# A change to a kernel

A Trainium2 kernel in raw Bass. Each change is traced through the code before it is run; then its result is given, and at the end why.

## The inputs

From the reference program:

~~~python
kernel_name = 'mk_metaformer_d1_conv_nchw128_r2_5d9802'
~~~

The reference program's inputs, by name, type and shape:

~~~text
x: float32 [4, 64, 32, 32]
L0_conv_wq: float32 [64, 64]
L0_conv_wk: float32 [64, 64]
L0_conv_wv: float32 [64, 64]
L0_conv_rel_x: float32 [4, 7]
L0_conv_rel_y: float32 [4, 7]
L0_ffn_ffn_w1: float32 [33, 19, 64, 256]
L0_ffn_ffn_b1: float32 [33, 19, 256]
L0_ffn_ffn_w2: float32 [33, 19, 256, 64]
L0_ffn_ffn_b2: float32 [33, 19, 64]
L0_ffn_wq: float32 [33, 19, 64, 64]
L0_ffn_wk: float32 [33, 19, 64, 64]
L0_ffn_wv: float32 [33, 19, 64, 64]
L0_ffn_wo: float32 [33, 19, 64, 64]
L0_ffn_attn_mask: bool [33, 19]
L0_ffn_ffn_mask: bool [33, 19]
~~~

## The kernel

This version passes the check below. Parts that the changes do not touch are left out, as marked.

~~~python
from contextlib import ExitStack
import concourse.bass as bass
from concourse import mybir
F32 = mybir.dt.float32
F32R = mybir.dt.float32r
I32 = mybir.dt.int32
U32 = mybir.dt.uint32
U8 = mybir.dt.uint8
ALU = mybir.AluOpType
ACT = mybir.ActivationFunctionType
X = mybir.AxisListType.X
P = 128
C = 64
HH, WW = 32, 32
NPOS = HH * WW
COLS = 2 * NPOS
KS, PAD = 7, 3
HP, WP = HH + 2 * PAD, WW + 2 * PAD
BR, BC = 8, 16
KR, KC = BR + KS - 1, BC + KS - 1
NKEY = KR * KC
NCH, CH = 3, 103
NPAIR = 16
XROW, YROW = 64, 96
TX, TY = 32 + KC - 1, 32 + KR - 1
NB, NOPS, HID = 33, 19, 256
NTILE = 16
NT = 2 * NTILE
NKC = NPOS // P
SCALE = float(C) ** -0.5
LN_C_EPS, LN_T_EPS = 1e-6, 1e-5
GBANK = (2, 6, 7, 6)
BBANK = (4, 5, 6, 7)
W2COLS = 2 * C + 2 + 1
def build(nc, x, w_qk, w_q, w_v, bias_tables, key_onehot, masks, ident, mean_mat, spread_mat, iotas,
          attn_mask, ffn_mask, attn_pack, ffn_w1, ffn_pack, out):
    with ExitStack() as ctx:
        def sb(name, shape, dt=F32):
            return ctx.enter_context(nc.sbuf_tensor(name, shape, dt))
        def sem(name):
            return ctx.enter_context(nc.semaphore(name))
        ps = ctx.enter_context(nc.psum_tensor("ps", [P, 8, 512], F32))
        eye = sb("eye", [P, P])
        mean_w = sb("mean_w", [P, P + 2 * 32])
        centre_w = sb("centre_w", [P, P])
        spread_w = sb("spread_w", [P, 2, P])
        idle_in = sb("idle_in", [P, 512])
        masks_xy = sb("masks_xy", [P, WW])
        wqk = sb("wqk", [P, P])
        wq_nat = sb("wq_nat", [C, C])
        wv_bd = sb("wv_bd", [P, P])
        rel_tab = sb("rel_tab", [C, TX + TY])
        tabs = sb("tabs", [P, (KC + KR) * 2 * 32])
        gx = tabs[:, 0:KC * 64].rearrange("p (s a r) -> p s a r", a=2, r=32)
        gy = tabs[:, KC * 64:(KC + KR) * 64].rearrange("p (s a r) -> p s a r", a=2, r=32)
        osum = tabs[:, 0:COLS]
        eps_c = sb("eps_c", [P, 2])
        ones_c = sb("ones_c", [P, 1])
        spare = sb("spare", [P, 1])
        x2 = sb("x2", [P, 2, HH, WW])
        xc = sb("xc", [P, COLS])
        sq = sb("sq", [P, COLS])
        h2 = sb("h2", [P, COLS])
        arena = sb("arena", [P, 2 * 2 * NKC * 512])
        n_q, n_k, n_v = 4 * NPOS, 4 * HP * WP, 2 * HP * WP
        q_aug = arena[:, 0:n_q].rearrange("p (a h w) -> p a h w", a=4, w=WW)
        k_aug = arena[:, n_q:n_q + n_k].rearrange("p (a h w) -> p a h w", a=4, w=WP)
        v_pad = arena[:, n_q + n_k:n_q + n_k + n_v].rearrange("p (a h w) -> p a h w", a=2, w=WP)
        prt = arena.rearrange("p (a b c q) -> p a b c q", a=2, b=2, c=NKC)
        q_st = sb("q_st", [P, 2, 2, BR * BC])
        v_st = sb("v_st", [P, 2, NCH * CH])
        v_key = sb("v_key", [P, 2, NCH, P])
        prob = sb("prob", [P, 2, 2, NCH * CH])
        prob_t = sb("prob_t", [P, 2, 2, NCH, P])
        negmax = sb("negmax", [P, 2, 2])
        rowsum = sb("rowsum", [P, 2, 2])
        rinv = sb("rinv", [P, 2, 2])
        masks8 = sb("masks8", [NOPS, 2, NB], U8)
        kinds = sb("kinds", [NOPS, 2, NB])
        iota = sb("iota", [NOPS, NB])
        ahead = sb("ahead", [NOPS, 2, 2 * NB])
        ahead_i = sb("ahead_i", [NOPS, NB + 1], I32)
        table = sb("table", [1, NOPS * (NB + 1)], I32)
        top8 = sb("top8", [1, 8])
        idx8 = sb("idx8", [1, 8], U32)
        wa = sb("wa", [C, 4, C])
        qk_bd = sb("qk_bd", [P, P])
        vo_bd = sb("vo_bd", [P, P])
        h_st = sb("h_st", [P, 2, 2, 2, NPOS], F32R)
        g_st = sb("g_st", [P, 2, 2, NPOS], F32R)
        h_f, g_f = h_st.bitcast(F32), g_st.bitcast(F32)
        vk = sb("vk", [P, 2, NKC, P])
        pr = sb("pr", [P, 2, NPOS])
        w1d = sb("w1d", [P, HID])
        w1_hi = sb("w1_hi", [P, HID], F32R)
        w1_st = sb("w1_st", [P, HID], F32R)
        w2p = sb("w2p", [P, W2COLS])
        hid = xc.rearrange("p (a b) -> p a b", a=4)
        hid2 = sq.rearrange("p (a b) -> p a b", a=4)
        next_steps = nc.dram_tensor("next_steps", (NOPS, NB + 1), I32, kind="Internal").ap()
        names = """x0_loaded x1_loaded eye_loaded w_loaded c_loaded m_loaded t_loaded tabs_zeroed mean_loaded s_loaded zeroed w_zeroed eps_set
            idle_set centre_ready centred centre_copied squared var_ready std_ready normed tab_ready tab_copied qk_ready q_copied
            k_copied v_ready v_copied bias_ready bias_added q_staged v_staged scores_ready
            negmax_ready exp_done rinv_ready probs_ready probs_turned pt_copied v_turned
            vk_copied pv_done mixed spread_ready row_turned dve_step op_max decided passed
            info_read section_done ffn_done table_ready table_spilled table_loaded
            inv_ready aw_loaded fw_loaded fold_ready fold_a fold_d g_ready g_high g_low
            vo_ready vo_copied s_ready s_negmax s_exp s_rinv s_prob s_turned s_pt s_pv
            a_stored w1_act w1_dve high_low_act high_low_dve hid_ready relu_act relu_dve
            hid_down z_ready summed stored""".split()
        S = {n: sem(n) for n in names}
        x_parts = [[x[2 * h + b2] for h in range(2)] for b2 in range(2)]
        o_parts = [[out[2 * h + b2].rearrange("c r w -> c (r w)") for h in range(2)] for b2 in range(2)]
        x2f = x2.rearrange("p a h w -> p (a h w)")
        block = ctx.enter_context(nc.Block())
        readers = 5
        def routing(eng):
            name = eng.engine.name
            op, entry, step, cur, last, stride, am, fm, n_att, n_ffn, event = (
                eng.alloc_register(f"{name}_{k}")
                for k in "op entry step cur last stride am fm n_att n_ffn event".split())
            for reg in (n_att, n_ffn, event, cur):
                eng.reg_mov(reg, 0)
            def sections():
                return eng.snap(n_att, min_val=0, max_val=NB) + eng.snap(n_ffn, min_val=0, max_val=NB)
            def load_next():
                eng.wait_ge(S["table_loaded"], 16)
                eng.wait_ge(S["decided"], sections() + 1)
                eng.sem_inc(S["passed"], 1)
                eng.load(op, idx8[0:1, 0:1])
                at = (eng.snap(op, min_val=0, max_val=NOPS - 1) * (NB + 1)
                      + eng.snap(cur, min_val=0, max_val=NB))
                eng.load(entry, table[0:1, bass.ds(at, 1)])
                eng.sem_inc(S["info_read"], 1)
                eng.reg_alu(step, entry, 2, op=ALU.arith_shift_right)
# ... lines 136 to 139 left out
            def run_event(attention, feed_forward):
                def section(mask, work, done):
                    with eng.If(eng.snap(mask, min_val=0, max_val=2) > 0):
                        work(eng.snap(n_att, min_val=0, max_val=NB),
                             eng.snap(n_ffn, min_val=0, max_val=NB),
                             eng.snap(event, min_val=0, max_val=NB),
                             eng.snap(eng.snap(step, min_val=0, max_val=NB - 1) * NOPS
                                      + eng.snap(op, min_val=0, max_val=NOPS - 1)))
                        eng.reg_add(done, done, 1)
                section(am, attention, n_att)
# ... lines 150 to 152 left out
            def run(attention, feed_forward):
                eng.reg_mov(last, step)
                with eng.Fori(step, NB, stride):
                    run_event(attention, feed_forward)
                    eng.reg_alu(stride, step, last, op=ALU.subtract)
                    eng.reg_mov(last, step)
            return load_next, run, sections
        @block.sync
        def _(sp):
# ... lines 162 to 174 left out
            for b in range(4):
                sp.dma_start(k_aug[C:P, b, :, :], key_onehot).then_inc(S["c_loaded"], 16)
            sp.wait_ge(S["table_ready"], 1)
            sp.dma_start(next_steps, ahead_i[:]).then_inc(S["table_spilled"], 16)
            sp.wait_ge(S["table_spilled"], 16)
            sp.dma_start(table[:], next_steps.rearrange("p n -> (p n)").unsqueeze(0)
                         ).then_inc(S["table_loaded"], 16)
            def attention(a, f, ev, row):
                sp.wait_ge(S["fold_d"], a + 1)
                sp.dma_start(wa[:], attn_pack[bass.ds(row, 1)].rearrange("o c k d -> (o c) k d")
                             ).then_inc(S["aw_loaded"], 16)
            def feed_forward(a, f, ev, row):
                sp.wait_ge(S["ffn_done"], f + 1)
                for h in range(2):
                    sp.dma_start(w1d[C * h:C * h + C, :],
                                 ffn_w1[bass.ds(row, 1)].rearrange("o c k -> (o c) k")
                                 ).then_inc(S["fw_loaded"], 16)
                sp.dma_start(w2p[:], ffn_pack[bass.ds(row, 1)].rearrange("o p k -> (o p) k")
                             ).then_inc(S["fw_loaded"], 16)
            load_next, run, sections = routing(sp)
            load_next()
            run(attention, feed_forward)
            base = sp.snap(4 * sp.snap(sections()))
            for j in range(4):
                sp.wait_ge(S["summed"], base + j + 1)
                sp.sem_inc(S["passed"], 1)
                for h in range(2):
                    sp.dma_start(o_parts[j // 2][h][:, (j % 2) * 512:(j % 2) * 512 + 512],
                                 osum[C * h:C * h + C, j * 512:j * 512 + 512]).then_inc(S["stored"], 16)
            sp.wait_ge(S["stored"], 16 * 8)
        @block.gpsimd
        def _(pool):
            nc.gpsimd.memset(ones_c[:], 1.0)
            nc.gpsimd.memset(wv_bd[:], 0.0).then_inc(S["w_zeroed"], 1)
            nc.gpsimd.memset(gx[:], 0.0)
            nc.gpsimd.memset(gy[:], 0.0).then_inc(S["tabs_zeroed"], 1)
            nc.gpsimd.memset(k_aug[0:C], 0.0)
            nc.gpsimd.memset(v_pad[:], 0.0)
            nc.gpsimd.memset(v_st[:], 0.0)
            nc.gpsimd.memset(prob[:], 0.0)
            nc.gpsimd.memset(qk_bd[:], 0.0)
            nc.gpsimd.memset(vo_bd[:], 0.0).then_inc(S["zeroed"], 1)
            def stage(b2, hb, xb, p, early=False):
                if early:
                    if xb == 0:
                        pool.wait_ge(S["q_copied"], 8)
                        pool.wait_ge(S["v_copied"], 4)
                    pool.wait_ge(S["bias_added"], 6 + 4 * xb)
                else:
                    pool.wait_ge(S["scores_ready"], p - 1)
                for h in range(2):
                    src = q_aug[:, bass.ds(2 * h + b2, 1), bass.ds(BR * hb, BR), BC * xb:BC * xb + BC]
                    ins = nc.gpsimd.tensor_tensor(
                        q_st[:, xb, h, :].rearrange("p (a r c) -> p a r c", a=1, c=BC), src,
                        ones_c[:].unsqueeze(2).unsqueeze(3).broadcast_to([P, 1, BR, BC]), ALU.mult)
                ins.then_inc(S["q_staged"], 1)
                if not early:
                    pool.wait_ge(S["v_turned"], p - 1)
                src = v_pad[:, bass.ds(b2, 1), bass.ds(BR * hb, KR), BC * xb:BC * xb + KC]
                nc.gpsimd.tensor_tensor(
                    v_st[:, xb, 0:NKEY].rearrange("p (a r c) -> p a r c", a=1, c=KC), src,
                    ones_c[:].unsqueeze(2).unsqueeze(3).broadcast_to([P, 1, KR, KC]), ALU.mult
                    ).then_inc(S["v_staged"], 1)
            for xb in range(2):
                stage(0, 0, xb, xb, early=True)
            pool.wait_ge(S["bias_added"], 12)
            for xb in range(2):
                stage(0, 1, xb, 2 + xb)
            pool.wait_ge(S["bias_added"], 16)
            with pool.Fori(2, 8) as r:
                b2 = pool.snap(r // 4)
                hb = pool.snap(r % 4)
                for xb in range(2):
                    stage(b2, hb, xb, 2 * r + xb)
            def add_up(j):
                s = slice(j * 512, j * 512 + 512)
                nc.gpsimd.tensor_tensor(osum[:, s], x2f[:, s], h2[:, s], ALU.add
                                        ).then_inc(S["summed"], 1)
            load_next, run, sections = routing(pool)
            load_next()
            for j in range(4):
                pool.wait_ge(S["normed"], 4 + j + 1)
                add_up(j)
            def attention(a, f, ev, row):
                for j in range(4):
                    pool.wait_ge(S["a_stored"], 4 * a + j + 1)
                    pool.sem_inc(S["passed"], 1)
                    add_up(j)
            def feed_forward(a, f, ev, row):
                for j in range(4):
                    pool.wait_ge(S["z_ready"], 4 * f + j + 1)
                    pool.sem_inc(S["passed"], 1)
                    add_up(j)
            run(attention, feed_forward)
        @block.tensor
        def _(pe):
            def centre(j):
                nc.tensor.matmul(ps[:, j, :], centre_w[:], x2f[:, j * 512:j * 512 + 512],
                                 start=True, stop=True).then_inc(S["centred"], 1)
            def variance(k, j):
                pe.wait_ge(S["squared"], 4 * k + j + 1)
                if j >= 2:
                    pe.wait_ge(S["normed"], 4 * k + j - 1)
                for s in range(4):
                    mm = nc.tensor.matmul(ps[32 * s:32 * s + 32, 4 + 2 * (j % 2), 0:P], mean_w[:, P:P + 32],
                                          sq[:, j * 512 + P * s:j * 512 + P * s + P], start=True, stop=True)
                mm.then_inc(S["var_ready"], 1)
            def spread(k, j):
                pe.wait_ge(S["inv_ready"], 4 * k + j + 1)
                for odd in range(2):
                    for r in range(2):
                        mm = nc.tensor.matmul(ps[:, 4 + 2 * (j % 2) + r, P * odd:P * odd + P],
                                              spread_w[C * r:C * r + C, odd, :],
                                              sq[C * r:C * r + C, j * 512:j * 512 + P], start=True, stop=True)
                mm.then_inc(S["spread_ready"], 1)
# ... lines 290 to 317 left out
            def queries_keys(j):
                pe.wait_ge(S["normed"], j + 1)
                for h in range(2):
                    if j >= 2:
                        pe.wait_ge(S["k_copied"], 2 * (j - 2) + h + 1)
                    nc.tensor.matmul(ps[:, 2 * (j % 2) + h, :], wqk[C * h:C * h + C, :],
                                     h2[C * h:C * h + C, j * 512:j * 512 + 512],
                                     start=True, stop=True).then_inc(S["qk_ready"], 1)
            def conv_values(j):
                pe.wait_ge(S["k_copied"], j + 5)
                nc.tensor.matmul(ps[:, j, :], wv_bd[:], h2[:, j * 512:j * 512 + 512],
                                 start=True, stop=True).then_inc(S["v_ready"], 1)
            h4 = h2.rearrange("p (a h w) -> p a h w", a=2, w=WW)
            def biases(k):
                for w in range(8 * k, 8 * k + 8):
                    cols = slice(w % 8 * 64, w % 8 * 64 + 64)
                    nc.tensor.matmul(ps[0:C, BBANK[k], cols],
                                     gx[:, (-w) % KC, :, :].rearrange("p a r -> p (a r)"),
                                     h4[:, :, :, w], start=True, stop=True)
                    mm = nc.tensor.matmul(ps[C:P, BBANK[k], cols],
                                          gy[:, (-w) % KR, :, :].rearrange("p a r -> p (a r)"),
                                          h4[:, :, w, :], start=True, stop=True)
                mm.then_inc(S["bias_ready"], 1)
            queries_keys(0)
            queries_keys(1)
            pe.wait_ge(S["normed"], 4)
            biases(0)
            biases(1)
            queries_keys(2)
            biases(2)
            queries_keys(3)
            biases(3)
            for j in range(4):
                conv_values(j)
            def scores(b2, hb, xb, p, early=False):
                pe.wait_ge(S["q_staged"], p + 1)
                if not early:
                    pe.wait_ge(S["exp_done"], p - 1)
                for h in range(2):
                    mm = nc.tensor.matmul(
                        ps[:, 2 * xb + h, 0:NKEY], q_st[:, xb, h, :],
                        k_aug[:, bass.ds(2 * h + b2, 1), bass.ds(BR * hb, KR), BC * xb:BC * xb + KC],
                        start=True, stop=True)
                mm.then_inc(S["scores_ready"], 1)
            def turn_values(pp, p, first=False):
                pe.wait_ge(S["v_staged"], p + 1)
                if not first:
                    pe.wait_ge(S["vk_copied"], p)
                for c in range(NCH):
                    mm = nc.tensor.transpose(ps[0:CH, 6, c * P:c * P + P],
                                             v_st[:, pp, c * CH:c * CH + CH], eye[:])
                mm.then_inc(S["v_turned"], 1)
            def turn_probs(pp, p, first=False):
                pe.wait_ge(S["probs_ready"], p + 1)
                if not first:
                    pe.wait_ge(S["pt_copied"], p)
                for h in range(2):
                    for c in range(NCH):
                        mm = nc.tensor.transpose(ps[0:CH, 4 + h, c * P:c * P + P],
                                                 prob[:, pp, h, c * CH:c * CH + CH], eye[:])
                mm.then_inc(S["probs_turned"], 1)
            def mix(pp, p, first=False):
                pe.wait_ge(S["pt_copied"], p + 1)
                pe.wait_ge(S["vk_copied"], p + 1)
                if not first:
                    pe.wait_ge(S["mixed"], p)
                for c in range(NCH):
                    for h in range(2):
                        mm = nc.tensor.matmul(ps[C * h:C * h + C, 7, 0:P],
                                              v_key[0:CH, pp, c, C * h:C * h + C],
                                              prob_t[0:CH, pp, h, c, :],
                                              start=(c == 0), stop=(c == NCH - 1))
                mm.then_inc(S["pv_done"], 1)
            pe.wait_ge(S["c_loaded"], 16 * 5)
            scores(0, 0, 0, 0, early=True)
            scores(0, 0, 1, 1, early=True)
            pe.wait_ge(S["bias_added"], 12)
            turn_probs(0, 0, first=True)
            pe.wait_ge(S["bias_added"], 16)
            turn_values(0, 0, first=True)
            def rest_of_first(b2, hb):
                scores(b2, hb, 0, 2)
                turn_values(1, 1)
                mix(0, 0, first=True)
                turn_probs(1, 1)
                scores(b2, hb, 1, 3)
                turn_values(0, 2)
                mix(1, 1)
            rest_of_first(0, 1)
            with pe.Fori(2, 8) as r:
                b2 = pe.snap(r // 4)
                hb = pe.snap(r % 4)
                for xb in range(2):
                    p = 2 * r + xb - 2
                    turn_probs(xb, p)
                    scores(b2, hb, xb, p + 2)
                    turn_values(1 - xb, p + 1)
                    mix(xb, p)
            def turn_row(bank, src=h2):
                nc.tensor.transpose(ps[0:1, bank, 0:P], src[:, 0:1], eye[:]).then_inc(S["row_turned"], 1)
            turn_probs(0, 14)
            turn_row(1, x2f)
            turn_values(1, 15)
            centre(0)
            mix(0, 14)
            turn_probs(1, 15)
            pe.wait_ge(S["decided"], 1)
            centre(1)
            centre(2)
            mix(1, 15)
            variance(1, 0)
            pe.wait_ge(S["mixed"], NPAIR)
            centre(3)
            variance(1, 1)
            spread(1, 0)
            spread(1, 1)
            variance(1, 2)
# ... lines 435 to 439 left out
            def attention(a, f, ev, row):
# ... lines 441 to 448 left out
                mm.then_inc(S["fold_ready"], 1)
                base = pe.snap(NT * a)
                parts = pe.snap(16 * pe.snap(a + f))
                def queries(b2, c):
                    if (b2, c) == (1, 1):
                        pe.wait_ge(S["g_low"], 8 * a + 4)
                    s0 = b2 * NPOS + c * 512
                    nc.tensor.matmul(ps[:, GBANK[2 * b2 + c], :], qk_bd[:], h2[:, s0:s0 + 512],
                                     start=True, stop=True).then_inc(S["g_ready"], 1)
                def values(b2, chunks, bank):
                    for i, c in enumerate(chunks):
                        s0 = b2 * NPOS + c * P
                        mm = nc.tensor.matmul(ps[:, bank + i // 4, (i % 4) * P:(i % 4) * P + P],
                                              h2[:, s0:s0 + P], vo_bd[:], start=True, stop=True)
                    mm.then_inc(S["vo_ready"], 1)
# ... lines 464 to 477 left out
                def tile_turn(n):
                    pe.wait_ge(S["s_prob"], base + n + 1)
                    if n == 0:
                        pe.wait_ge(S["vo_copied"], 3 * a + 1)
                    else:
                        pe.wait_ge(S["s_pt"], base + n)
                    for c in range(NKC):
                        mm = nc.tensor.transpose(ps[:, 4 + c // 4, (c % 4) * P:(c % 4) * P + P],
                                                 pr[:, n % 2, c * P:c * P + P], eye[:])
                    mm.then_inc(S["s_turned"], 1)
# ... lines 488 to 541 left out
            def feed_forward(a, f, ev, row):
                pe.wait_ge(S["normed"], 8)
                pe.wait_ge(S["w1_act"], f + 1)
                pe.wait_ge(S["w1_dve"], 2 * f + 2)
                parts = pe.snap(16 * pe.snap(a + f))
                def up(t):
                    b2, s0 = t // 2, t % 2 * 512
# ... lines 549 to 559 left out
                def down(t):
                    pe.wait_ge(S["relu_act"], 8 * f + 2 * t + 2)
                    pe.wait_ge(S["relu_dve"], 8 * f + 2 * t + 2)
                    src = hid if t % 2 == 0 else hid2
                    for c in range(2):
                        for h in range(2):
                            mm = nc.tensor.matmul(ps[C * h:C * h + C, 4 + t % 3, :],
                                                  w2p[:, c * C:c * C + C], src[:, 2 * h + c, :],
                                                  start=(c == 0), stop=(c == 1))
                    mm.then_inc(S["hid_down"], 1)
# ... lines 570 to 582 left out
        def _(act):
            def load_table(func):
                nc.scalar.activation(spare[:, 0:1], eps_c[:, 0:1], func)
            def square(k, j):
                act.wait_ge(S["centred"], 4 * k + j + 1)
                nc.scalar.activation(sq[:, j * 512:j * 512 + 512], ps[:, j, :],
                                     ACT.Square).then_inc(S["squared"], 1)
                nc.scalar.copy(xc[:, j * 512:j * 512 + 512], ps[:, j, :]).then_inc(S["centre_copied"], 1)
            def root(k, j):
                act.wait_ge(S["var_ready"], 4 * k + j + 1)
                nc.scalar.activation(sq[:, j * 512:j * 512 + P], ps[:, 4 + 2 * (j % 2), 0:P], ACT.Sqrt,
                                     bias=eps_c[:, k:k + 1]).then_inc(S["std_ready"], 1)
# ... lines 595 to 605 left out
            act.wait_ge(S["tab_ready"], 1)
            for h in range(2):
                for tab, at, n in ((gx, 0, KC), (gy, TX, KR)):
                    src = ps[C * h:C * h + C, 7, at:at + 1]
                    shifted = bass.AP(tensor=src.tensor, offset=src.offset,
                                      ap=[list(src.ap[0]), [1, n], [1, 32]])
                    nc.scalar.copy(tab[C * h:C * h + C, :, h, :], shifted
                                   ).then_inc(S["tab_copied"], 1)
            square(0, 0)
            square(0, 1)
            root(0, 0)
            square(0, 2)
            root(0, 1)
            square(0, 3)
            root(0, 2)
            root(0, 3)
            act.wait_ge(S["zeroed"], 1)
            for j in range(4):
                for h in range(2):
                    act.wait_ge(S["qk_ready"], 2 * j + h + 1)
                    r0 = 16 * (j % 2)
                    nc.scalar.copy(q_aug[0:C, 2 * h + j // 2, r0:r0 + 16, :],
                                   ps[0:C, 2 * (j % 2) + h, :].rearrange("p (r w) -> p r w", w=WW)
                                   ).then_inc(S["q_copied"], 1)
                    nc.scalar.copy(k_aug[0:C, 2 * h + j // 2, PAD + r0:PAD + r0 + 16, PAD:PAD + WW],
                                   ps[C:P, 2 * (j % 2) + h, :].rearrange("p (r w) -> p r w", w=WW)
                                   ).then_inc(S["k_copied"], 1)
            for j in range(4):
                act.wait_ge(S["v_ready"], j + 1)
                r0 = PAD + 16 * (j % 2)
                nc.scalar.copy(v_pad[:, j // 2, r0:r0 + 16, PAD:PAD + WW],
                               ps[:, j, :].rearrange("p (r w) -> p r w", w=WW)
                               ).then_inc(S["v_copied"], 1)
            def exps(pp, p, early=False):
                act.wait_ge(S["negmax_ready"], p + 1)
                if not early:
                    act.wait_ge(S["probs_turned"], p - 1)
                for h in range(2):
                    ins = nc.scalar.activation(prob[:, pp, h, 0:NKEY], ps[:, 2 * pp + h, 0:NKEY],
                                               ACT.Exp, bias=negmax[:, pp, h:h + 1],
                                               accum_out=rowsum[:, pp, h:h + 1])
                ins.then_inc(S["exp_done"], 1)
            def copy_turned(pp, p, early=False):
                act.wait_ge(S["probs_turned"], p + 1)
                if not early:
                    act.wait_ge(S["pv_done"], p - 1)
                for h in range(2):
                    ins = nc.scalar.copy(prob_t[0:CH, pp, h, :, :],
                                         ps[0:CH, 4 + h, 0:NCH * P].rearrange("p (c q) -> p c q", c=NCH))
                ins.then_inc(S["pt_copied"], 1)
            exps(0, 0, early=True)
            exps(1, 1, early=True)
            for pp in range(2):
                copy_turned(pp, pp, early=True)
                exps(pp, pp + 2)
            with act.Fori(1, 7) as r:
                for pp in range(2):
                    copy_turned(pp, 2 * r + pp)
# ... lines 664 to 676 left out
            def high(t, h):
                rows = slice(C * h, C * h + C)
                nc.scalar.copy(h_st[rows, t // 2, h, 0, t % 2 * 512:t % 2 * 512 + 512],
                               h2[rows, t * 512:t * 512 + 512]).then_inc(S["high_low_act"], 1)
            def low(parts, t, h):
                act.wait_ge(S["high_low_dve"], parts + 4 * t + 2 + 2 * h)
                s = slice(t % 2 * 512, t % 2 * 512 + 512)
                nc.scalar.copy(h_st[C * (1 - h):C * (1 - h) + C, t // 2, h, 1, s],
                               h_f[C * h:C * h + C, t // 2, h, 1, s]).then_inc(S["high_low_act"], 1)
            load_next, run, sections = routing(act)
# ... lines 687 to 693 left out
            def attention(a, f, ev, row):
                base = act.snap(NT * a)
                parts = act.snap(16 * act.snap(a + f))
                def query_high(b2, c, h):
                    act.wait_ge(S["g_ready"], 4 * a + 2 * b2 + c + 1)
                    nc.scalar.copy(g_st[C * h:C * h + C, b2, h, c * 512:c * 512 + 512],
                                   ps[C * h:C * h + C, GBANK[2 * b2 + c], :]
                                   ).then_inc(S["g_high"], 1)
                def copy_values(i, b2, c0, bank, banks):
                    act.wait_ge(S["vo_ready"], 3 * a + i + 1)
                    nc.scalar.copy(vk[:, b2, c0:c0 + 4 * banks, :],
                                   ps[:, bank:bank + banks, :].rearrange("p b (c d) -> p (b c) d", c=4)
                                   ).then_inc(S["vo_copied"], 1)
                def exps(n):
                    act.wait_ge(S["s_negmax"], base + n + 1)
                    if n >= 2:
                        act.wait_ge(S["s_turned"], base + n - 1)
                    nc.scalar.activation(pr[:, n % 2, :], ps[:, 2 * (n % 2):2 * (n % 2) + 2, :],
                                         ACT.Exp, bias=negmax[:, 0, n % 2:n % 2 + 1],
                                         accum_out=rowsum[:, 0, n % 2:n % 2 + 1]
                                         ).then_inc(S["s_exp"], 1)
                act.wait_ge(S["fold_ready"], a + 1)
                for h in range(2):
                    ins = nc.scalar.mul(qk_bd[C * h:C * h + C, C * h:C * h + C],
                                        ps[C * h:C * h + C, 0, 0:C], SCALE)
                ins.then_inc(S["fold_a"], 1)
                query_high(0, 0, 0)
                query_high(0, 0, 1)
                exps(0)
                copy_values(0, 0, 0, 4, 2)
                def next_high(t, h):
                    act.wait_ge(S["a_stored"], 4 * a + t + 1)
                    high(t, h)
# ... lines 727 to 739 left out
                for n in range(NT):
# ... lines 741 to 745 left out
                    q0 = (n // 2 % 4) * P
                    nc.scalar.copy(prt[:, n // 8 % 2, n % 2, :, q0:q0 + P],
                                   ps[:, 4:6, :].rearrange("p b (c q) -> p (b c) q", c=4)
                                   ).then_inc(S["s_pt"], 1)
                    if n in between:
                        between[n]()
            def feed_forward(a, f, ev, row):
                act.wait_ge(S["normed"], 8)
                act.wait_ge(S["fw_loaded"], 48 * (f + 1))
                nc.scalar.copy(w1_st[0:C, :], w1d[0:C, :]).then_inc(S["w1_act"], 1)
                parts = act.snap(16 * act.snap(a + f))
                def relu(t, h):
                    dst = hid if t % 2 == 0 else hid2
                    act.wait_ge(S["hid_ready"], 8 * f + 2 * t + h + 1)
                    if t >= 2:
                        act.wait_ge(S["hid_down"], 4 * f + t - 1)
                    nc.scalar.activation(dst[:, 2 * h, :], ps[:, 2 * h, :], ACT.Relu,
                                         bias=w2p[:, 2 * C:2 * C + 1]).then_inc(S["relu_act"], 1)
                for t in range(2):
# ... lines 765 to 782 left out
        def _(dve):
# ... lines 784 to 791 left out
            def make_table():
                steps = [0]
                def step(ins):
                    steps[0] += 1
                    ins.then_inc(S["dve_step"], 1)
                    dve.wait_ge(S["dve_step"], steps[0])
                dve.wait_ge(S["m_loaded"], 48)
                step(nc.vector.memset(ahead[:], 4.0 * NB))
                step(nc.vector.tensor_copy(kinds[:], masks8[:]))
                step(nc.vector.scalar_tensor_tensor(kinds[:, 0, :], kinds[:, 1, :], 2.0, kinds[:, 0, :],
                                                    ALU.mult, ALU.add))
                step(nc.vector.tensor_scalar(kinds[:, 1, :], kinds[:, 0, :], 0.0, 4.0 * NB,
                                             ALU.is_equal, ALU.mult))
                step(nc.vector.tensor_tensor(kinds[:, 0, :], kinds[:, 0, :], iota[:], ALU.add))
                step(nc.vector.tensor_tensor(ahead[:, 0, 0:NB], kinds[:, 0, :], kinds[:, 1, :], ALU.max))
                by, at = 1, 0
                while by < NB:
                    step(nc.vector.tensor_tensor(ahead[:, 1 - at, 0:NB], ahead[:, at, 0:NB],
                                                 ahead[:, at, by:by + NB], ALU.min))
                    by, at = 2 * by, 1 - at
                nc.vector.tensor_copy(ahead_i[:], ahead[:, at, 0:NB + 1]).then_inc(S["table_ready"], 1)
            def inverse(k, j):
                rstd = sq[:, j * 512:j * 512 + P]
                dve.wait_ge(S["std_ready"], 4 * k + j + 1)
                nc.vector.reciprocal(rstd, rstd).then_inc(S["inv_ready"], 1)
            def scale(k, j):
                at, bank = j * 512, 4 + 2 * (j % 2)
                dve.wait_ge(S["centre_copied"], 4 * k + j + 1)
                dve.wait_ge(S["spread_ready"], 4 * k + j + 1)
                nc.vector.tensor_tensor(h2[:, at:at + 512].rearrange("p (b q) -> p b q", b=2),
                                        xc[:, at:at + 512].rearrange("p (b q) -> p b q", b=2),
                                        ps[:, bank:bank + 2, 0:256], ALU.mult).then_inc(S["normed"], 1)
            inverse(0, 0)
            inverse(0, 1)
            scale(0, 0)
            scale(0, 1)
            inverse(0, 2)
            inverse(0, 3)
            scale(0, 2)
            scale(0, 3)
            make_table()
            dve.wait_ge(S["c_loaded"], 16 * 5)
            def add_bias(k, by_row):
                dve.wait_ge(S["bias_ready"], k + 1)
                for h in range(2):
                    at = C * by_row + 32 * h
                    if not by_row:
                        dst = q_aug[XROW:XROW + 32, 2 * h:2 * h + 2, :, 8 * k:8 * k + 8].rearrange(
                            "p a r w -> p w a r")
                    else:
                        dst = q_aug[YROW:YROW + 32, 2 * h:2 * h + 2, 8 * k:8 * k + 8, :].rearrange(
                            "p a r w -> p r a w")
                    nc.vector.tensor_tensor(
                        dst, ps[at:at + 32, BBANK[k], :].rearrange("p (w a r) -> p w a r", w=8, a=2),
                        masks_xy[at:at + 32, 8 * k:8 * k + 8].unsqueeze(2).unsqueeze(3)
                        .broadcast_to([32, 8, 2, HH]), ALU.add).then_inc(S["bias_added"], 1)
            for k, by_row in ((0, 0), (0, 1), (1, 0), (2, 0), (3, 0)):
                add_bias(k, by_row)
            def maxima(pp, p):
                dve.wait_ge(S["scores_ready"], p + 1)
                nc.vector.tensor_reduce(negmax[:, pp, :], ps[:, 2 * pp:2 * pp + 2, 0:NKEY], X, ALU.max,
                                        negate=True).then_inc(S["negmax_ready"], 1)
            def normalise(pp, p):
                dve.wait_ge(S["exp_done"], p + 1)
                nc.vector.reciprocal(rinv[:, pp, :], rowsum[:, pp, :]).then_inc(S["rinv_ready"], 1)
                dve.wait_ge(S["rinv_ready"], p + 1)
                for h in range(2):
                    ins = nc.vector.tensor_scalar(prob[:, pp, h, 0:NKEY], prob[:, pp, h, 0:NKEY],
                                                  rinv[:, pp, h:h + 1], None, ALU.mult)
                ins.then_inc(S["probs_ready"], 1)
            def copy_values(pp, p, early=False):
                dve.wait_ge(S["v_turned"], p + 1)
                if not early:
                    dve.wait_ge(S["pv_done"], p - 1)
                nc.vector.tensor_copy(v_key[0:CH, pp, :, :],
                                      ps[0:CH, 6, 0:NCH * P].rearrange("p (c d) -> p c d", c=NCH)
                                      ).then_inc(S["vk_copied"], 1)
            def add_mixed(b2, hb, xb, p):
                dve.wait_ge(S["pv_done"], p + 1)
                win = x2[:, bass.ds(b2, 1), bass.ds(BR * hb, BR), BC * xb:BC * xb + BC]
                nc.vector.tensor_tensor(win, win,
                                        ps[:, 7, 0:P].rearrange("p (a r c) -> p a r c", a=1, c=BC),
                                        ALU.add).then_inc(S["mixed"], 1)
            maxima(0, 0)
            add_bias(1, 1)
# ... lines 877 to 879 left out
            add_bias(3, 1)
            copy_values(0, 0, early=True)
            normalise(1, 1)
            maxima(0, 2)
            copy_values(1, 1, early=True)
            add_mixed(0, 0, 0, 0)
            normalise(0, 2)
            maxima(1, 3)
            copy_values(0, 2)
            add_mixed(0, 0, 1, 1)
            with dve.Fori(1, 7) as r:
                b2 = dve.snap(r // 4)
                hb = dve.snap(r % 4)
                for xb in range(2):
                    p = 2 * r + xb
                    normalise(1 - xb, p + 1)
                    maxima(xb, p + 2)
                    copy_values(1 - xb, p + 1)
                    add_mixed(b2, hb, xb, p)
            def decide(n, bank, ev=None):
                dve.wait_ge(S["row_turned"], n + 1)
                if ev is not None:
                    dve.wait_ge(S["info_read"], readers * ev + readers)
                dve.sem_inc(S["passed"], 1)
                nc.vector.max(top8[:], ps[0:1, bank, 0:NOPS]).then_inc(S["op_max"], 1)
                dve.wait_ge(S["op_max"], n + 1)
                dve.sem_inc(S["passed"], 1)
                nc.vector.max_index(idx8[:], top8[:], ps[0:1, bank, 0:NOPS]).then_inc(S["decided"], 1)
            def high_low(parts, t, h):
                rows = slice(C * h, C * h + C)
                s, cols = slice(t % 2 * 512, t % 2 * 512 + 512), slice(t * 512, t * 512 + 512)
                nc.vector.tensor_copy(h_st[C * (1 - h):C * (1 - h) + C, t // 2, h, 0, s],
                                      h2[rows, cols]).then_inc(S["high_low_dve"], 1)
                dve.wait_ge(S["high_low_act"], parts + 4 * t + 1 + h)
                nc.vector.tensor_tensor(h_st[rows, t // 2, h, 1, s], h2[rows, cols],
                                        h_f[rows, t // 2, h, 0, s], ALU.subtract
                                        ).then_inc(S["high_low_dve"], 1)
            def first_parts(j):
                dve.wait_ge(S["normed"], 5)
                high_low(0, 0, j)
# ... lines 920 to 940 left out
            def attention(a, f, ev, row):
                base = dve.snap(NT * a)
                parts = dve.snap(16 * dve.snap(a + f))
                def query_low(b2, c, h):
                    dve.wait_ge(S["g_high"], 8 * a + 4 * b2 + 2 * c + h + 1)
                    s = slice(c * 512, c * 512 + 512)
                    nc.vector.tensor_tensor(g_st[C * (1 - h):C * (1 - h) + C, b2, h, s],
                                            ps[C * h:C * h + C, GBANK[2 * b2 + c], :],
                                            g_f[C * h:C * h + C, b2, h, s], ALU.subtract
                                            ).then_inc(S["g_low"], 1)
                def maxima(n):
                    dve.wait_ge(S["s_ready"], base + n + 1)
                    nc.vector.tensor_reduce(negmax[:, 0, n % 2:n % 2 + 1],
                                            ps[:, 2 * (n % 2):2 * (n % 2) + 2, :],
                                            mybir.AxisListType.XY, ALU.max, negate=True
                                            ).then_inc(S["s_negmax"], 1)
                def normalise(n):
                    dve.wait_ge(S["s_exp"], base + n + 1)
                    nc.vector.reciprocal(rinv[:, 0, n % 2:n % 2 + 1], rowsum[:, 0, n % 2:n % 2 + 1]
                                         ).then_inc(S["s_rinv"], 1)
                    dve.wait_ge(S["s_rinv"], base + n + 1)
                    nc.vector.tensor_scalar(pr[:, n % 2, :], pr[:, n % 2, :],
                                            rinv[:, 0, n % 2:n % 2 + 1], None, ALU.mult
                                            ).then_inc(S["s_prob"], 1)
                def store(g):
                    dve.wait_ge(S["s_pv"], 4 * a + g + 1)
                    dve.wait_ge(S["summed"], 4 * dve.snap(a + f) + g + 1)
                    nc.vector.tensor_copy(h2[:, g * 512:g * 512 + 512], ps[:, 7 - g % 2, :]
                                          ).then_inc(S["a_stored"], 1)
                dve.wait_ge(S["fold_ready"], a + 1)
                for h in range(2):
                    ins = nc.vector.tensor_copy(vo_bd[C * h:C * h + C, C * h:C * h + C],
                                                ps[C * h:C * h + C, 1, 0:C])
                ins.then_inc(S["fold_d"], 1)
                query_low(0, 0, 0)
                query_low(0, 0, 1)
                maxima(0)
                maxima(1)
                def next_high_low(t, h):
                    dve.wait_ge(S["a_stored"], 4 * a + t + 1)
                    high_low(parts + 16, t, h)
# ... lines 982 to 1000 left out
            def feed_forward(a, f, ev, row):
# ... lines 1002 to 1007 left out
                def relu(t, h):
                    dst = hid if t % 2 == 0 else hid2
                    dve.wait_ge(S["hid_ready"], 8 * f + 2 * t + h + 1)
                    nc.vector.tensor_scalar(dst[:, 2 * h + 1, :], ps[:, 2 * h + 1, :],
                                            w2p[:, 2 * C + 1:2 * C + 2], 0.0, ALU.add, ALU.max
                                            ).then_inc(S["relu_dve"], 1)
                def store(t):
                    dve.wait_ge(S["hid_down"], 4 * f + t + 1)
                    dve.wait_ge(S["summed"], 4 * dve.snap(a + f) + t + 1)
                    nc.vector.tensor_scalar(h2[:, t * 512:t * 512 + 512], ps[:, 4 + t % 3, :],
                                            w2p[:, 2 * C + 2:2 * C + 3], None, ALU.add
                                            ).then_inc(S["z_ready"], 1)
# ... lines 1020 to 1039 left out
def constants():
# ... lines 1041 to 1065 left out
    iotas = np.tile(4.0 * np.arange(NB, dtype=np.float32), (NOPS, 1))
    return key_onehot, masks, ident, mean_mat, spread_mat, iotas
def kernel(x, L0_conv_wq, L0_conv_wk, L0_conv_wv, L0_conv_rel_x, L0_conv_rel_y,
# ... lines 1069 to 1080 left out
        table, rel, period, length, at = ((0, rel_x, KC, TX, 0) if d < half else (1, rel_y, KR, TY, TX))
# ... lines 1082 to 1091 left out
    b2 = np.concatenate([flat(L0_ffn_ffn_b2)] * 2, axis=1)[:, :, None]
# ... lines 1093 to 1109 left out
    handles = {k: nc.dram_tensor(f"in_{k}", a.shape, mybir.dt.from_np(a.dtype), kind="ExternalInput").ap()
               for k, a in arrays.items()}
    out = nc.dram_tensor("out", x.shape, F32, kind="ExternalOutput").ap()
# ... lines 1113 to 1116 left out
~~~

## The check

Each version is built for the chip and then run in the instruction-level simulator with its race detector on. The run must end, and the outputs must be finite and agree with the reference within bounds. A version can fail by a data race, a semaphore race, a deadlock, NaN or inf, wrong values, a read of memory that it has not written, or a refusal by the build. The simulator fills memory that was never written with NaN and refuses most reads of bytes that still belong to an earlier tile. The race detector takes semaphore waits and drains, with what follows from them, as order. Queue order serves between TensorE's matmuls and transposes, except in the row-tile case below; on another engine it does not order a compute instruction's write after an earlier compute instruction's read, whatever the distance. It also counts as data races, when nothing orders them, two engines on one PSUM bank and 32-partition quadrant, reads included; two matmuls from different row tiles of one tiling mode into one bank and quadrant; and two Pool instructions in which different Q7 cores both read or both write the same 16 partitions, the cores being counted from each operand's start partition. A wait on an engine's compute instruction covers its earlier compute instructions. Most reads of SBUF or PSUM bytes last written under another tensor's name are refused, padding included.

## Change 1, to the kernel above

~~~diff
--- before.py
+++ after.py
@@ -63,11 +63,11 @@
         h2 = sb("h2", [P, COLS])
         arena = sb("arena", [P, 2 * 2 * NKC * 512])
         n_q, n_k, n_v = 4 * NPOS, 4 * HP * WP, 2 * HP * WP
-        q_aug = arena[:, 0:n_q].rearrange("p (a h w) -> p a h w", a=4, w=WW)
+        q_aug = arena[:, 0:n_q].rearrange("p (a x h w) -> p a x h w", a=4, x=2, w=BC)
+        q_blk = arena[:, 0:n_q].rearrange("p (a x n q) -> p a x n q", a=4, x=2, q=BR * BC)
         k_aug = arena[:, n_q:n_q + n_k].rearrange("p (a h w) -> p a h w", a=4, w=WP)
         v_pad = arena[:, n_q + n_k:n_q + n_k + n_v].rearrange("p (a h w) -> p a h w", a=2, w=WP)
         prt = arena.rearrange("p (a b c q) -> p a b c q", a=2, b=2, c=NKC)
-        q_st = sb("q_st", [P, 2, 2, BR * BC])
         v_st = sb("v_st", [P, 2, NCH * CH])
         v_key = sb("v_key", [P, 2, NCH, P])
         prob = sb("prob", [P, 2, 2, NCH * CH])
@@ -100,7 +100,7 @@
         next_steps = nc.dram_tensor("next_steps", (NOPS, NB + 1), I32, kind="Internal").ap()
         names = """x0_loaded x1_loaded eye_loaded w_loaded c_loaded m_loaded t_loaded tabs_zeroed mean_loaded s_loaded zeroed w_zeroed eps_set
             idle_set centre_ready centred centre_copied squared var_ready std_ready normed tab_ready tab_copied qk_ready q_copied
-            k_copied v_ready v_copied bias_ready bias_added q_staged v_staged scores_ready
+            k_copied v_ready v_copied bias_ready bias_added v_staged scores_ready
             negmax_ready exp_done rinv_ready probs_ready probs_turned pt_copied v_turned
             vk_copied pv_done mixed spread_ready row_turned dve_step op_max decided passed
             info_read section_done ffn_done table_ready table_spilled table_loaded
@@ -216,19 +216,8 @@
             nc.gpsimd.memset(vo_bd[:], 0.0).then_inc(S["zeroed"], 1)
             def stage(b2, hb, xb, p, early=False):
                 if early:
-                    if xb == 0:
-                        pool.wait_ge(S["q_copied"], 8)
-                        pool.wait_ge(S["v_copied"], 4)
-                    pool.wait_ge(S["bias_added"], 6 + 4 * xb)
+                    pool.wait_ge(S["v_copied"], 4)
                 else:
-                    pool.wait_ge(S["scores_ready"], p - 1)
-                for h in range(2):
-                    src = q_aug[:, bass.ds(2 * h + b2, 1), bass.ds(BR * hb, BR), BC * xb:BC * xb + BC]
-                    ins = nc.gpsimd.tensor_tensor(
-                        q_st[:, xb, h, :].rearrange("p (a r c) -> p a r c", a=1, c=BC), src,
-                        ones_c[:].unsqueeze(2).unsqueeze(3).broadcast_to([P, 1, BR, BC]), ALU.mult)
-                ins.then_inc(S["q_staged"], 1)
-                if not early:
                     pool.wait_ge(S["v_turned"], p - 1)
                 src = v_pad[:, bass.ds(b2, 1), bass.ds(BR * hb, KR), BC * xb:BC * xb + KC]
                 nc.gpsimd.tensor_tensor(
@@ -237,10 +226,8 @@
                     ).then_inc(S["v_staged"], 1)
             for xb in range(2):
                 stage(0, 0, xb, xb, early=True)
-            pool.wait_ge(S["bias_added"], 12)
             for xb in range(2):
                 stage(0, 1, xb, 2 + xb)
-            pool.wait_ge(S["bias_added"], 16)
             with pool.Fori(2, 8) as r:
                 b2 = pool.snap(r // 4)
                 hb = pool.snap(r % 4)
@@ -350,13 +337,17 @@
             for j in range(4):
                 conv_values(j)
             def scores(b2, hb, xb, p, early=False):
-                pe.wait_ge(S["q_staged"], p + 1)
-                if not early:
+                if early:
+                    pe.wait_ge(S["q_copied"], 8)
+                    pe.wait_ge(S["v_copied"], 2 + 2 * xb)
+                    pe.wait_ge(S["bias_added"], 6 + 4 * xb)
+                else:
                     pe.wait_ge(S["exp_done"], p - 1)
                 for h in range(2):
                     mm = nc.tensor.matmul(
-                        ps[:, 2 * xb + h, 0:NKEY], q_st[:, xb, h, :],
-                        k_aug[:, bass.ds(2 * h + b2, 1), bass.ds(BR * hb, KR), BC * xb:BC * xb + KC],
+                        ps[:, 2 * xb + h, 0:NKEY],
+                        q_blk[:, 2 * h + b2, xb, hb, :],
+                        k_aug[:, 2 * h + b2, BR * hb:BR * hb + KR, BC * xb:BC * xb + KC],
                         start=True, stop=True)
                 mm.then_inc(S["scores_ready"], 1)
             def turn_values(pp, p, first=False):
@@ -404,13 +395,11 @@
                 turn_values(0, 2)
                 mix(1, 1)
             rest_of_first(0, 1)
-            with pe.Fori(2, 8) as r:
-                b2 = pe.snap(r // 4)
-                hb = pe.snap(r % 4)
+            for r in range(2, 8):
                 for xb in range(2):
                     p = 2 * r + xb - 2
                     turn_probs(xb, p)
-                    scores(b2, hb, xb, p + 2)
+                    scores(r // 4, r % 4, xb, p + 2)
                     turn_values(1 - xb, p + 1)
                     mix(xb, p)
             def turn_row(bank, src=h2):
@@ -624,8 +613,8 @@
                 for h in range(2):
                     act.wait_ge(S["qk_ready"], 2 * j + h + 1)
                     r0 = 16 * (j % 2)
-                    nc.scalar.copy(q_aug[0:C, 2 * h + j // 2, r0:r0 + 16, :],
-                                   ps[0:C, 2 * (j % 2) + h, :].rearrange("p (r w) -> p r w", w=WW)
+                    nc.scalar.copy(q_aug[0:C, 2 * h + j // 2, :, r0:r0 + 16, :].rearrange("p x r w -> p r x w"),
+                                   ps[0:C, 2 * (j % 2) + h, :].rearrange("p (r x w) -> p r x w", x=2, w=BC)
                                    ).then_inc(S["q_copied"], 1)
                     nc.scalar.copy(k_aug[0:C, 2 * h + j // 2, PAD + r0:PAD + r0 + 16, PAD:PAD + WW],
                                    ps[C:P, 2 * (j % 2) + h, :].rearrange("p (r w) -> p r w", w=WW)
@@ -836,15 +825,16 @@
                 for h in range(2):
                     at = C * by_row + 32 * h
                     if not by_row:
-                        dst = q_aug[XROW:XROW + 32, 2 * h:2 * h + 2, :, 8 * k:8 * k + 8].rearrange(
+                        dst = q_aug[XROW:XROW + 32, 2 * h:2 * h + 2, k // 2, :, 8 * (k % 2):8 * (k % 2) + 8].rearrange(
                             "p a r w -> p w a r")
                     else:
-                        dst = q_aug[YROW:YROW + 32, 2 * h:2 * h + 2, 8 * k:8 * k + 8, :].rearrange(
-                            "p a r w -> p r a w")
+                        dst = q_aug[YROW:YROW + 32, 2 * h:2 * h + 2, :, 8 * k:8 * k + 8, :].rearrange(
+                            "p a x r w -> p r (a x) w")
+                    m = dst.shape[2]
                     nc.vector.tensor_tensor(
-                        dst, ps[at:at + 32, BBANK[k], :].rearrange("p (w a r) -> p w a r", w=8, a=2),
+                        dst, ps[at:at + 32, BBANK[k], :].rearrange("p (w m r) -> p w m r", w=8, m=m),
                         masks_xy[at:at + 32, 8 * k:8 * k + 8].unsqueeze(2).unsqueeze(3)
-                        .broadcast_to([32, 8, 2, HH]), ALU.add).then_inc(S["bias_added"], 1)
+                        .broadcast_to([32, 8, m, 64 // m]), ALU.add).then_inc(S["bias_added"], 1)
             for k, by_row in ((0, 0), (0, 1), (1, 0), (2, 0), (3, 0)):
                 add_bias(k, by_row)
             def maxima(pp, p):
~~~

### Trace

1. Hunks in order.
 - `q_aug` becomes `p a x h w` with w=16, and `q_blk` is a second view of the same arena columns; the tensor `q_st` goes.
 - The semaphore name `q_staged` goes.
 - Pool `stage` loses its query copies and the waits on `q_copied`, `bias_added` and `scores_ready`, keeping `v_copied` and `v_turned`.
 - Pool's waits on `bias_added` 12 and 16 go.
 - PE `scores` reads `q_blk` and static `k_aug`, with new early waits (banks 0 to 3).
 - PE's loop over r=2..7 is unrolled in Python.
 - The ACT copy into `q_aug` is reshaped.
 - DVE `add_bias` is reshaped for both forms.

2. Layout. `n_q` = 4*1024 = 4096. `q_aug` strides are a 1024, x 512, h 16, w 1. `q_blk` is 4*2*4*128 = 4096, strides a 1024, x 512, n 128, q 1. Block hb starts at hb*128 = (8*hb)*16, so it is rows 8hb..8hb+7 of half x, in (r c) order, as `q_st` held them. For hb=3 it covers 384..511, inside x's 512. The views agree. Space falls by 512 fp32 per partition.

3. ACT copy. Destination `q_aug[0:C, a, :, r0:r0+16, :]` is [64,2,16,16], turned to [64,16,2,16]. The source is 512 columns as r=16, x=2, w=16. Source column 32r+16x+w goes to a*1024+512x+16(r0+r)+w. For j=1, r0=16 and rows 16..31 are written. Three free dims, PSUM to SBUF, start partitions 0 and 0. Legal, and the values land correctly.

4. DVE column form, k=2: `q_aug[XROW:XROW+32, 2h:2h+2, 1, :, 0:8]` has dims p,a,r,w, turned to [32,8,2,32]; m=2 and 64//m=32, so PSUM reads w,a,r as before. The columns are x=1, w 0..7, that is image columns 16..23 = 8k. k=3 gives 24..31, k=1 gives x=0, 8..15. Correct.

5. DVE row form: [32,2,2,8,16] is turned to `p r (a x) w`. Can a and x merge? The a stride 1024 equals 2*512, so one dim of 4 at stride 512; shape [32,8,4,16], m=4, 64//m=16. PE wrote each 64-column group as (a, column) from `h4[:, :, w, :]`: index a*32+col = (a*2+x)*16+c. That is the m,r split used. The mask broadcasts to [32,8,4,16] with its value on dim 1, the row. Three free dims on each operand, within the three-pattern form the Trainium skill lists for tensor_tensor in its VectorE operand page; one input is PSUM.

6. Is all of `q_aug` written before PE reads it? Partitions 0..63 come from ACT under `q_copied` (8 increments, wait 8). Partitions 64..95 and 96..127 come from DVE. `bias_added` rises by 2 per call: (0,0) 2, (0,1) 4, (1,0) 6, (2,0) 8, (3,0) 10, (1,1) 12. Scores p=0 reads x=0, rows 0..7: it needs columns k=0,1 and row block 0, all done at 6. Scores p=1 reads x=1 and needs k=2,3: done at 10. Matching waits are `6 + 4 * xb`.

7. Do DVE writes still running overlap PE's p=0 read? The read is 0..127 and 2048..2175 of the arena. `add_bias(2,0)` starts at 512 (h=0) or 2560 (h=1); `add_bias(1,1)` starts at row 8, offset 128 or 2176. Disjoint. For p=1 the reads are 512..639 and 2560..2687; row block 1's x=1 share starts at 640 and 2688. Disjoint as well.

8. p=2 (hb=1) needs row block 1. The queue passes `pe.wait_ge(S["bias_added"], 12)` and then 16 before `rest_of_first`, so all row blocks are complete for p=2..15. The loss of Pool's 12 and 16 waits costs nothing there. Lines 877 to 879 are left out; they must hold the increments from 12 to 14, and the diff does not touch them.

9. PSUM banks for the early scores. `conv_values` filled banks 0..3 and ACT reads them under `v_copied`. p=0 writes banks 0,1 after `v_copied` 2; p=1 writes banks 2,3 after 4. Those ACT instructions have completed. Earlier ACT q/k reads lie before the `k_copied` 8 wait in `conv_values(3)`. No two engines share a bank there.

10. Later scores: p=2 waits `exp_done` 1, p=3 waits 2, p=17-2=15 waits 14. Exp p-2 was the last reader of the pair of banks, and it waited on `negmax_ready`, which covers DVE's read. Without `q_staged` PE can arrive earlier, but the bank guard is complete. `negmax[:, pp]` is rewritten only after `scores_ready` p+1, hence after exp p-2 read it.

11. Is `k_aug` ready? The image part is covered by `k_copied` 8, the zero border by ACT's wait on `zeroed` before those copies, and the one-hot partitions by `c_loaded` 80. Static slices: hb=3 gives rows 24..37 of 38, xb=1 gives columns 16..37. Moving operand [128,14,22] = 308 elements against output `0:NKEY` = 308, one bank; `biases` already pairs a 3-D moving operand with a 2-D output. Stationary is [128,128], contiguous, partitions 0..127 for both.

12. Pool `stage`. p=0,1 wait `v_copied` 4; ACT waited `zeroed` first, so Pool's memsets of `v_pad`, `v_st` and `ones_c` are complete through that chain. p=2 waits `v_turned` 1, p=3 waits 2, p=15 waits 14: `turn_values` p-2 has read the slot being overwritten. The removed `scores_ready` wait guarded only `q_st`.

13. Did other engines get ordering from `v_staged` that carried the removed waits? `turn_values(0,0)` writes bank 6, read by `add_bias(2,*)`; PE itself waited `bias_added` 16. `turn_probs(0,0)` writes banks 4,5, read for k=0,1, closed by 12. `mix` writes bank 7 (k=3), closed by 16.

14. Pool's later `osum` writes overlay `gx`,`gy`, read by PE in `biases`. Pool waits `normed` 5, from a DVE scale that waited `spread_ready` from PE, later than `biases`. Closed.

15. Arena reuse as `prt`: ACT writes it after `s_turned`, a PE increment behind all scores on PE. The Trainium skill's TensorE page says matmuls start and complete in program order, so that covers PE's new direct reads of `q_aug`. Pool's `v_pad` reads reach PE through `v_staged`. The names are all the arena's own, so no foreign-name read.

16. Deadlock? PE waits for `bias_added` 6 and 10, which DVE reaches with no need of scores: it needs only `bias_ready`, tables and `c_loaded`. `v_copied` needs only `v_ready`, already issued. DVE then does `maxima(0,0)` on `scores_ready` 1, then reaches 12. Pool's v stage needs `v_copied` and PE's turns only.

17. Unrolled loop: r=2 gives p=2,3 with scores 4,5 at b2=0, hb=2; r=4 gives p=6 and scores 8 at b2=1, hb=0; r=7 gives p=12,13 and scores 14,15 at b2=1, hb=3. The tail takes 14 and 15. Same sequence as before. All printed uses of `q_staged` and `q_st` are removed.

18. Weighing: no fault was met. The riskiest new access is PE reading `q_blk` for p=0 while DVE still writes other parts of `q_aug`; `pe.wait_ge(S["bias_added"], 6 + 4 * xb)` with the disjoint ranges of step 7 closes it. The remaining doubt is the `(a x)` merge in the builder, whose strides do combine. The forecast is a pass.

Verdict before the run: it passes the check (chance of passing: 91 in 100).

### Result

The version passed the check. It also gave the right result on a Trainium2 chip.

## Why change 1 passed

A near version failed with a data race:

~~~text
PsumBankConflict: PSUM bank conflict (core 0): PE WRITE(ps) and the earlier Activation READ(ps) both use PSUM bank 0, partitions 0-31, and nothing orders them: the earlier instruction is Activation instruction #42 and engine PE is only synchronized with Activation instructions through #41.
Prior Instruction I-2164 : ACT TensorCopy wait:S[v_ready]>=1 out=[dt.float32@arena_set+9989:[[16384, 128], [38, 16], [1, 32]]] in=[dt.float32@ps_set:[[4096, 128], [1, 512]]]  update:S[v_copied]++1
[cut]
~~~

From that version to this one:

~~~diff
--- before.py
+++ after.py
@@ -340,4 +340,5 @@
                 if early:
                     pe.wait_ge(S["q_copied"], 8)
+                    pe.wait_ge(S["v_copied"], 2 + 2 * xb)
                     pe.wait_ge(S["bias_added"], 6 + 4 * xb)
                 else:
~~~

The riskiest spot is the first `scores` call, which writes PSUM banks 0 and 1. ACT's `v_pad` copies read those banks just before. Previously PE waited on `q_staged`, and Pool had passed `pool.wait_ge(S["v_copied"], 4)` first, so ACT's reads were ordered through Pool. The change removes that chain.

`pe.wait_ge(S["v_copied"], 2 + 2 * xb)` replaces it: 2 covers banks 0 and 1 for `xb=0`, and 4 covers banks 2 and 3 for `xb=1`. The near version lacked only this line. Its message names ACT instruction #42, the copy waiting `S[v_ready]>=1` that reads `ps` bank 0, with PE synchronized only through #41. #41 is likely the last key copy, reached by `k_copied` 8. Neither `q_copied` 8 nor `bias_added` 6 covers the value copy: ACT issues it after the last query copy, and DVE never waits on it. The printed part does not identify the PE write by id; it is likely the first matmul of `scores(0, 0, 0, 0, early=True)`.

The deciding rule is that two engines on one PSUM bank and 32-partition quadrant must be ordered. The message applies it, and the Trainium skill's PSUM page calls such overlap a hardware collision. The new `q_blk` reads are ordered by `q_copied` and `bias_added`, on ranges disjoint from DVE's later writes.

The trace in hindsight. The forecast was right. Step 9 decided it: `v_copied` 2 before banks 0,1 and 4 before banks 2,3 is exactly what the near version lacked. Recounted: `bias_added` reaches 6 after (1,0), 10 after (3,0) and 12 after (1,1); the p=0 reads 0..127 and 2048..2175 do not meet writes starting at 128, 512, 2176 or 2560. The pass settles step 18's doubt about the `(a x)` merge in the builder, and the chip's right result supports the layout. Step 8 leaned on left-out lines for the count from 12 to 14; the diff leaves them alone.

To carry over. When a staging copy on another engine is removed, list every wait that its semaphore carried to the consumer, including those guarding the consumer's PSUM output banks against an earlier reader, and check that each, unless it guarded only the staging buffer, is restated on the consumer itself or still reaches it through another chain.
